# A change to a kernel

A Trainium2 kernel in Tile for eight cores. Each change is traced through the code before it is run; then its result is given, and at the end why.

## The inputs

From the reference program:

~~~python
kernel_name = 'mk_conv_attn_hybrid_d2_conv_nhwc256_r2_bd814d'
~~~

The reference program's inputs, by name, type and shape, before any split over the cores:

~~~text
x: bfloat16 [4, 32, 32, 128]
L0_conv_Wq: bfloat16 [128, 128]
L0_conv_Wk: bfloat16 [128, 128]
L0_conv_Wv: bfloat16 [128, 128]
L0_conv_w_lr: bfloat16 [128]
L0_conv_w_forget: bfloat16 [128]
L0_conv_w_eta: bfloat16 [128]
L0_conv_w1_0: bfloat16 [128, 256]
L0_conv_w2_0: bfloat16 [256, 128]
L0_conv_w1_1: bfloat16 [128, 256]
L0_conv_w2_1: bfloat16 [256, 128]
L1_attn_Wt: bfloat16 [128, 32]
L1_attn_Wx: bfloat16 [128, 32]
L1_attn_bh: bfloat16 [32]
L1_attn_Wa: bfloat16 [32, 1]
L1_attn_ba: bfloat16 [1]
L1_ffn_Wr: bfloat16 [128, 8]
L1_ffn_br: bfloat16 [8]
L1_ffn_ln_g: bfloat16 [8, 128]
L1_ffn_ln_b: bfloat16 [8, 128]
L1_ffn_W1: bfloat16 [8, 128, 512]
L1_ffn_b1: bfloat16 [8, 512]
L1_ffn_W2: bfloat16 [8, 512, 128]
L1_ffn_b2: bfloat16 [8, 128]
~~~

## The kernel

This version passes the check below. Parts that the changes do not touch are left out, as marked.

~~~python
import contextlib
import math
import ml_dtypes
import numpy as np
import concourse.bass as bass
from concourse import mybir
AF = mybir.ActivationFunctionType
ALU = mybir.AluOpType
AX = mybir.AxisListType
BF = mybir.dt.bfloat16
F32 = mybir.dt.float32
PSUM = bass.MemoryType.PSUM
GC1 = math.sqrt(2.0 / math.pi)
GA = 0.044715
NT = 32
NEG = -30000.0
def input_shard_spec():
    return {"x": (("core_a", "core_b"), None, None, None)}
def _consts():
    p = np.arange(128)
    g4 = (p[:, None] // 4 == p[None, :] // 4).astype(np.float32) / 4.0
    lg = np.zeros((128, 4, 128), np.float32)
# ... lines 23 to 30 left out
    s = np.arange(160)
    band = ((p[:, None] <= s[None, :]) & (s[None, :] <= p[:, None] + 31)).astype(np.float32)
    cb = np.concatenate([eye, band], axis=1).astype(ml_dtypes.bfloat16)
    msk = np.zeros((2, 128, 32, 4), np.float32)
    for t in range(128):
        for r in range(32):
# ... lines 37 to 39 left out
            if t + o >= 144:
                msk[1, t, r, 3] = NEG
    return cf, cb, msk.reshape(2, 128, 128)
def kernel(tc, ins, outs):
    nc = tc.nc
    pe, ve, ac, gp, sp = nc.tensor, nc.vector, nc.scalar, nc.gpsimd, nc.sync
# ... lines 46 to 57 left out
    def powr(out, in_, pre, e):
        n = in_.shape[0]
        if e not in ph_:
            ph_[e] = cst.tile([128, 8], F32, name="pw%d" % len(ph_))
            gp.memset(ph_[e][:], e)
        if pre is not None:
            ve.tensor_scalar(out, in_, pre[0], None, pre[1])
            in_ = out
        gp.tensor_tensor(out, in_, ph_[e][0:n, 0 : in_.shape[1]], ALU.pow)
    def mm(out, lhsT, rhs, start, stop, skip=False):
        return pe.matmul(out, lhsT, rhs, start=start, stop=stop, skip_group_check=skip)
    with tc.tile_pool(name="cst", bufs=1) as cst:
        eyef = cst.tile([128, 128], F32, name="eyef")
        eyeb = cst.tile([128, 128], BF, name="eyeb")
        band = cst.tile([128, 160], BF, name="band")
        g4 = cst.tile([128, 128], F32, name="g4")
        lg = cst.tile([128, 4, 128], F32, name="lg")
        ind = cst.tile([128, 8, 32], F32, name="ind")
        maskt = cst.tile([128, 32, 4], BF, name="maskt")
        xall = cst.tile([128, 8, 128], BF, name="xall")
        xv = xf.rearrange("(j p) c -> p j c", p=128)
        wkx = cst.tile([128, 131], BF, name="wkx")
        wq = cst.tile([128, 128], BF, name="wq")
        wv = cst.tile([128, 128], BF, name="wv")
        w10 = cst.tile([128, 256], BF, name="w10")
        a_w = cst.tile([128, 2, 128], BF, name="a_w")
        b_w = cst.tile([128, 256], BF, name="b_w")
        d_w = cst.tile([128, 2, 128], BF, name="d_w")
        glp = cst.tile([64, 32, 2, 32], BF, name="glp")
        dum = cst.tile([1, 4], F32, name="dum")
        ve.memset(dum[:], 0.0)
        ac.activation(dum[0:1, 0:1], dum[0:1, 1:2], AF.Gelu_apprx_tanh)
        sp.dma_start(out=xall[:, 0:4, :], in_=xv[:, 0:4, :])
        ac.dma_start(out=xall[:, 4:8, :], in_=xv[:, 4:8, :])
        gp.dma_start(out=eyeb[:], in_=cb_d[:, 0:128])
        sp.dma_start(out=g4[:], in_=cf_d[:, 0:128])
        ac.dma_start(out=wkx[:, 0:128], in_=ins["L0_conv_Wk"][:, :])
# ... lines 95 to 97 left out
        ac.dma_start(out=wv[:], in_=ins["L0_conv_Wv"][:, :])
# ... lines 99 to 102 left out
        sp.dma_start(out=d_w[:], in_=ins["L0_conv_w2_1"].rearrange("(c p) d -> p c d", p=128))
        gp.memset(glp[:], 0.0)
        xown = cst.tile([128, 2, 2, 128], BF, name="xown")
        xnat = cst.tile([128, 4, 128], BF, name="xnat")
        xwin = cst.tile([128, 5, 128], BF, name="xwin")
        wt4 = cst.tile([128, 32], BF, name="wt4")
        wx4 = cst.tile([128, 32], BF, name="wx4")
        bh4 = cst.tile([128, 1], BF, name="bh4")
        wabd = cst.tile([128, 4], BF, name="wabd")
        w1 = cst.tile([128, 8, 512], BF, name="w1")
        w2 = cst.tile([128, 8, 4, 128], BF, name="w2")
        wr_b = cst.tile([128, 8], BF, name="wr_b")
        br_b = cst.tile([1, 8], BF, name="br_b")
        lngb = cst.tile([8, 2, 128], BF, name="lngb")
        b1r = cst.tile([32, 128], BF, name="b1r")
        b2r = cst.tile([8, 128], BF, name="b2r")
        onesr = cst.tile([1, 128], BF, name="onesr")
# ... lines 120 to 139 left out
        hm = cst.tile([64, 1], F32, name="hm")
# ... lines 141 to 154 left out
        ktok = cst.tile([128, 8, 128], BF, name="ktok")
        kT = cst.tile([128, 1024], BF, name="kT")
        kaT = cst.tile([128, 32, 32], BF, name="kaT")
        nvT = cst.tile([128, 1024], BF, name="nvT")
        xnT = cst.tile([128, 1024], BF, name="xnT")
        gnsb = cst.tile([128, 2], F32, name="gnsb")
        coef = lambda n, w=32: cst.tile([128, w], F32, name=n)
        sT, omf, eta, b2, rb2, soe, ooe = (coef(n) for n in ("sT", "omf", "eta", "b2", "rb2", "soe", "ooe"))
        al, bpre, rb = coef("al", 33), coef("bpre", 33), coef("rb", 33)
        kbT = cst.tile([128, 1024], BF, name="kbT")
        kvbT = cst.tile([128, 1024], BF, name="kvbT")
        cc_ = cst.tile([128, 8, 32], F32, name="cc")
        c2 = cst.tile([128, 8, 32], F32, name="c2")
        every = [cst.tile([128, 8, 256], BF, name="every%d" % i) for i in range(2)]
        mine = [cst.tile([128, 2, 128], BF, name="mine%d" % i) for i in range(2)]
        fws = cst.tile([128, 4, 256], BF, name="fws")
        w1g = cst.tile([128, 8, 512], BF, name="w1g")
        gT = cst.tile([128, 8], F32, name="gT")
        bT = cst.tile([128, 8], BF, name="bT")
        ABT0 = cst.tile([128, 2, 256], BF, name="ABT0")
        DT0 = cst.tile([128, 256], BF, name="DT0")
        xwT = cst.tile([128, 544], BF, name="xwT")
        qraw = cst.tile([128, 5, 128], F32, name="qraw")
        qs = cst.tile([128, 5], F32, name="qs")
        qr = cst.tile([128, 5], F32, name="qr")
        gp.memset(qs[:], 1.0)
        ks31 = cst.tile([64, 128], BF, name="ks31")
        qtok = cst.tile([128, 5, 128], BF, name="qtok")
        v32 = lambda t: t[:].rearrange("p (t i) -> p t i", i=32)
        bc = lambda c, a, n: c[:, a : a + n, None].to_broadcast([128, n, 32])
        with tc.tile_pool(name="su", bufs=1) as su, tc.tile_pool(name="sups", bufs=1, space=PSUM) as sups:
            st = su.tile([128, 2, 6], F32, name="st")
            pxt = []
            for h in range(2):
                p = sups.tile([128, 512], BF, name="pxt%d" % h)
# ... lines 190 to 193 left out
            mv = su.tile([128, 2], F32, name="mv")
            ve.bn_aggr(mv[:], st[:])
            m2 = su.tile([128, 1], F32, name="m2")
            ve.tensor_tensor(m2[:], mv[:, 0:1], mv[:, 0:1], ALU.mult)
            ve.tensor_tensor(mv[:, 1:2], mv[:, 1:2], m2[:], ALU.add)
            pg = sups.tile([128, 2], F32, name="pg", tag="ps", bufs=1)
            mm(pg[:], g4[:], mv[:], True, True)
            gm = su.tile([128, 2], F32, name="gm")
            ve.tensor_copy(gm[:], pg[:])
            gm2 = su.tile([128, 1], F32, name="gm2")
            ve.tensor_tensor(gm2[:], gm[:, 0:1], gm[:, 0:1], ALU.mult)
            gv = su.tile([128, 1], F32, name="gv")
# ... lines 206 to 210 left out
            p0 = sups.tile([128, 512], F32, name="pv", tag="pv", bufs=1)
            p1_ = sups.tile([128, 256], F32, name="pkt", tag="pkt", bufs=1)
# ... lines 213 to 218 left out
            th = su.tile([128, 8, 3], F32, name="th")
            ss = su.tile([128, 8], F32, name="ss")
            pw = sups.tile([128, 8, 3], F32, name="pw")
            pks = []
            for h in range(2):
                pk = sups.tile([128, 4, 128], F32, name="pk%d" % h)
# ... lines 225 to 231 left out
            sq = su.tile([128, 4, 128], F32, name="sq")
            ac.activation(sq[:], pks[0][:], AF.Square)
            ve.reduce_sum(ss[:, 0:4], sq[:], AX.X)
            sq1 = su.tile([128, 128], F32, name="sq1")
            for j in range(4):
                ac.activation(sq1[:], pks[1][:, j, :], AF.Square, accum_out=ss[:, 4 + j : 5 + j])
            ac.activation(th[:], pw[:], AF.Tanh, scale=0.5)
            rs = su.tile([128, 8], F32, name="rs")
            e0 = su.tile([128, 32], F32, name="e0")
            e1 = su.tile([128, 32], F32, name="e1")
            zer = su.tile([128, 32], F32, name="zer")
            ret = su.tile([128, 32], F32, name="ret")
# ... lines 244 to 247 left out
            def scaled(eng, b):
                s8, c8 = slice(8 * b, 8 * b + 8), slice(256 * b, 256 * b + 256)
                return [
                    lambda: eng.tensor_tensor(kaT[:, s8, :], v32(kT)[:, s8, :], bc(al, 8 * b, 8), ALU.mult),
                    lambda: eng.tensor_tensor(v32(kbT)[:, s8, :], v32(kT)[:, s8, :], bc(rb, 8 * b, 8), ALU.mult),
                    lambda: eng.tensor_tensor(nvT[:, c8], nvT[:, c8], kT[:, c8], ALU.add),
                    lambda: eng.tensor_tensor(v32(kvbT)[:, s8, :], v32(nvT)[:, s8, :], bc(rb, 8 * b, 8), ALU.mult),
                ]
            pco = sups.tile([128, 4, 24], F32, name="pco", tag="ps", bufs=1)
# ... lines 257 to 259 left out
            for h in range(2):
                pv = sups.tile([128, 512], F32, name="pv", tag=("pv", "pxt0")[h], bufs=1)
# ... lines 262 to 266 left out
            def ktok_(h):
                ve.tensor_tensor(ktok[:, 4 * h : 4 * h + 4, :], pks[h][:], rs[:, 4 * h : 4 * h + 4, None].to_broadcast([128, 4, 128]), ALU.mult)
                pkt = sups.tile([128, 512], BF, name="pkt", tag="pkt", bufs=1)
                for j in range(4):
                    pe.transpose(pkt[:, 128 * j : 128 * j + 128], ktok[:, 4 * h + j, :], eyeb[:])
                ac.activation(kT[:, 512 * h : 512 * h + 512], pkt[:], AF.Copy)
            with tc.manual_schedule(engines={mybir.EngineType.DVE, mybir.EngineType.Activation}):
                for h in range(2):
# ... lines 275 to 287 left out
                indb = cst.tile([128, 8, 32], F32, name="indb")
                eb = cst.tile([128, 8, 32], F32, name="eb")
                fb = cst.tile([128, 8, 32], F32, name="fb")
                mm_ = cst.tile([128, 8, 32], F32, name="mm_")
                gp.tensor_copy(eb[:], eta[:, None, :].to_broadcast([128, 8, 32]))
                gp.tensor_copy(fb[:], omf[:, None, :].to_broadcast([128, 8, 32]))
                gp.memset(eb[:, :, 0:1], 0.0)
                gp.memset(fb[:, :, 0:1], 0.0)
                gp.tensor_tensor(indb[:], ind[:], bpre[:, None, 1:33].to_broadcast([128, 8, 32]), ALU.mult)
                ve.reciprocal(rb[:], bpre[:])
                ve.tensor_tensor(ret[:], bpre[:, 0:32], rb[:, 1:33], ALU.mult)
# ... lines 299 to 308 left out
                ve.tensor_tensor_scan(f2(cc_), f2(fb), f2(mm_), 0.0, ALU.mult, ALU.add)
                ve.tensor_tensor(f2(c2), f2(cc_), f2(indb), ALU.subtract)
        ET = mybir.EngineType
        with (
            tc.tile_pool(name="sc", bufs=1) as sc,
            tc.tile_pool(name="scps", bufs=1, space=PSUM) as scps,
            tc.manual_schedule(engines={ET.PE, ET.Activation, ET.DVE, ET.Pool}),
        ):
            gc = sc.tile([128, 8, 1024], BF, name="gc")
            hist = sc.tile([128, 8, 256], BF, name="hist")
            def tk(shape):
                return scps.tile(shape, F32, name="tk", tag="tk", bufs=3)
            def glp_piece(b):
                t0 = 2 * b + 1
                n = min(2, NT - t0)
                pgl = tk([64, 2, 32])
                for t in range(t0, t0 + n):
                    for c in range(2):
                        mm(pgl[32 * c : 32 * c + 32, t - t0, :], kT[:, 32 * t - 32 : 32 * t], kT[:, 32 * t : 32 * t + 32], True, True)
                def fin():
                    for c in range(2):
                        rw = slice(32 * c, 32 * c + 32)
                        ve.tensor_tensor(
                            glp[rw, t0 : t0 + n, c, :], pgl[rw, 0:n, :], bpre[rw, t0 : t0 + n, None].to_broadcast([32, n, 32]), ALU.mult
                        )
                return fin
            def gram_piece(j, a, n):
                pgc = tk([128, 8, 32])
                mm(pgc[:, 0:n, :].rearrange("p a b -> p (a b)"), kT[:, 128 * j : 128 * j + 128], kT[:, 32 * a : 32 * (a + n)], True, True)
                raw = sc.tile([128, 8, 32], F32, name="graw", tag="graw", bufs=2)
                ac.activation(raw[:, 0:n, :], pgc[:, 0:n, :], AF.Copy)
                gp.tensor_tensor(
                    gc[:, j, 32 * a : 32 * (a + n)].rearrange("p (a b) -> p a b", b=32),
                    raw[:, 0:n, :],
                    c2[:, j, a - 1 : a + n - 1, None].to_broadcast([128, n, 32]),
                    ALU.mult,
                )
            pieces = []
            for t0 in range(0, NT, 8):
                for j in range(8):
                    a = max(t0, 4 * j + 2)
                    if a < t0 + 8:
                        pieces.append((j, a, t0 + 8 - a))
            npiece = 0
            ks = sc.tile([128, 8, 128], BF, name="ks")
            ABT, DT = ABT0, DT0
            A, B, D = a_w[:], b_w[:], d_w[:]
            vA = scps.tile([128, 256], F32, name="vA")[:]
            vB = scps.tile([128, 256], F32, name="vB")[:]
            def newpa():
                return scps.tile([128, 64], F32, name="pa", tag="pa", bufs=1)
            def pa_prefetch(pa, t):
                nh = (t - 2) // 4 + 1 if t >= 2 else 0
                ops = []
                for c in range(2):
                    o = pa[:, 32 * c : 32 * c + 32]
                    ops.append((o, w10[:, 128 * c : 128 * c + 128], kaT[:, t, :], c == 0, t == 0 and c == 1, True))
                for j in range(nh):
                    rows = 32 * ((t - 2) % 4 + 1) if j == nh - 1 else 128
                    for c in range(2):
                        o = pa[:, 32 * c : 32 * c + 32]
                        ops.append((o, hist[0:rows, j, 128 * c : 128 * c + 128], gc[0:rows, j, 32 * t : 32 * t + 32], False, False, True))
                return [lambda a=a: mm(*a) for a in ops]
            def st_(shape, name, dt=BF, bufs=2):
                return sc.tile(shape, dt, name=name, tag=name, bufs=bufs)
            K3 = 1.0 / (3 * GA)
            KAP = 6.0 * GC1 * GA
            npiece = 0
            wn = [128, 128, 128, 128, 32]
            def query(k):
                w = k // 3
                n, cols = wn[w], slice(128 * w, 128 * w + wn[w])
                if k % 3 == 2:
                    sq1 = sc.tile([128, 128], F32, name="sq1", tag="sq1", bufs=2)
                    return lambda: ac.activation(sq1[0:n, :], qraw[0:n, w, :], AF.Square, accum_out=qs[0:n, w : w + 1])
                p = tk([128, 128])
                if k % 3 == 0:
                    mm(p[:, 0:n], xwin[0:n, w, :], eyeb[0:n, 0:n], True, True)
                    return lambda: ac.activation(xwT[:, cols], p[:, 0:n], AF.Identity, bias=gnsb[:, 1:2], scale=gnsb[:, 0:1])
                mm(p[0:n, :], xwT[:, cols], wq[:], True, True)
                return lambda: ac.activation(qraw[0:n, w, :], p[0:n, :], AF.Copy)
            def query_norm():
                gp.tensor_scalar(qs[:], qs[:], 1e-24, 0.0, ALU.max, ALU.add)
                powr(qr[:], qs[:], None, -0.5)
            def query_scale(w):
                n = wn[w]
                gp.tensor_scalar(qtok[0:n, w, :], qraw[0:n, w, :], qr[0:n, w : w + 1], 0.0, ALU.mult, ALU.add)
            qpool = {15: [query_norm]}
            for w in range(5):
                qpool[17 + w] = [lambda w=w: query_scale(w)]
            pool_extra = [f for b in range(1, 4) for f in scaled(gp, b)]
            pa = newpa()
            for f in pa_prefetch(pa, 0):
                f()
            flat = lambda x: x if len(x.shape) == 2 else x.rearrange("p a b -> p (a b)")
            todo = lambda n: tail.pop(n)() if n in tail else None
            tail = {}
            U = {"A": flat(A), "B": B, "D": flat(D)}
            us = sc.tile([128, 256], F32, name="us", tag="us", bufs=2)
            gp.tensor_scalar(us[:], U["D"], ooe[:, 0:1], 0.0, ALU.mult, ALU.add)
            vD = None
            for t in range(NT):
                tok = slice(32 * t, 32 * t + 32)
                last = t == NT - 1
                rs_ = (t + 1) % 8 == 0
                if last:
                    xst = contextlib.ExitStack()
                    outs_ = [every[0][:], every[1][:]]
                    col = xst.enter_context(tc.collective(replica_groups=[list(range(8))], shared_outs=outs_, sems=2))
                    def send(i):
                        col.remote_dma_broadcast_einops(
                            every[i][:], mine[i][:].rearrange("p a b -> p (a b)"), remote_sem=col.sems[i], repeat="R p f -> S p R f"
                        )
                g0 = st_([128, 64], "g0")
                ac.activation(g0[:], pa[:], AF.Gelu_apprx_tanh)
                y0 = st_([128, 64], "y0", F32)
                ac.activation(y0[:], pa[:], AF.Square)
                todo("gram")
                if t % 8 == 0 and t:
                    for v in (vA, vB):
                        ac.activation(v, v, AF.Copy, scale=bpre[:, t : t + 1])
                p1 = scps.tile([128, 32], F32, name="ph", tag="ph", bufs=1)
                mm(p1[:], eyeb[:], kbT[:, tok], True, False)
                for c in range(2):
                    mm(p1[:], U["A"][:, 128 * c : 128 * c + 128], g0[:, 32 * c : 32 * c + 32], False, c == 1)
                h1 = st_([128, 32], "h1")
                ve.tensor_scalar(h1[:], p1[:], b2[:, t : t + 1], None, ALU.mult)
                z0 = st_([128, 64], "z0", F32)
                ve.scalar_tensor_tensor(z0[:], y0[:], 1.0 / GA, pa[:], ALU.add, ALU.mult)
                v0 = st_([128, 64], "v0", F32)
                ve.scalar_tensor_tensor(v0[:], y0[:], K3, g0[:], ALU.add, ALU.mult)
                q0 = st_([128, 64], "q0", F32)
                ve.tensor_scalar(q0[:], v0[:], -0.5 * KAP, 0.5, ALU.mult, ALU.add)
                if last:
                    pf = tk([128, 256])
                    for j in range(8):
                        n = 128 if j < 7 else 96
                        mm(pf[:], ks[0:n, j, :], hist[0:n, j, :], j == 0, j == 7)
                    hc = bass.ds(half * 128, 128)
                    fpre = sc.tile([128, 128], F32, name="fpre")
                    ve.scalar_tensor_tensor(fpre[:], w10[:, hc], al[:, 32:33], pf[:, hc], ALU.mult, ALU.add)
                    ve.tensor_scalar(fpre[:], fpre[:], 0.25, None, ALU.mult)
                t1 = tk([32, 256])
                for c in range(2):
                    mm(t1[:, 128 * c : 128 * c + 128], g0[:, 32 * c : 32 * c + 32], eyeb[:], True, True)
                todo("Atr")
                g0t = st_([32, 256], "g0t")
                ac.activation(g0t[:], t1[:], AF.Copy)
                t0 = st_([128, 64], "t0", F32)
                ac.activation(t0[:], z0[:], AF.Tanh, scale=GC1 * GA)
                pb = scps.tile([128, 64], F32, name="pc", tag="pc", bufs=1)
                for c in range(2):
                    mm(pb[:, 32 * c : 32 * c + 32], U["B"][:, 128 * c : 128 * c + 128], h1[:], True, True)
                g1 = st_([128, 64], "g1")
                ac.activation(g1[:], pb[:], AF.Gelu_apprx_tanh)
                y1 = st_([128, 64], "y1", F32)
                ac.activation(y1[:], pb[:], AF.Square)
                todo("Btr")
                todo("Dtr")
                todo("DTc")
                p2 = scps.tile([128, 32], F32, name="ph", tag="ph", bufs=1)
                mm(p2[:], eyeb[:], kvbT[:, tok], True, False)
                for c in range(2):
                    mm(p2[:], U["A"][:, 128 * c : 128 * c + 128], g0[:, 32 * c : 32 * c + 32], False, False)
                for c in range(2):
                    mm(p2[:], U["D"][:, 128 * c : 128 * c + 128], g1[:, 32 * c : 32 * c + 32], False, c == 1)
                v1 = st_([128, 64], "v1", F32)
                ve.scalar_tensor_tensor(v1[:], y1[:], K3, g1[:], ALU.add, ALU.mult)
                z1 = st_([128, 64], "z1", F32)
                ve.scalar_tensor_tensor(z1[:], y1[:], 1.0 / GA, pb[:], ALU.add, ALU.mult)
                t1_ = st_([128, 64], "t1_", F32)
                ac.activation(t1_[:], z1[:], AF.Tanh, scale=GC1 * GA)
                if "ABTc" in tail:
                    ABT = tail["ABTc"]()
                AT, BT = ABT[:, 0, :], ABT[:, 1, :]
                tg = tk([32, 512])
                for c in range(2):
                    mm(tg[:, 128 * c : 128 * c + 128], g1[:, 32 * c : 32 * c + 32], eyeb[:], True, True)
                mm(tg[:, 384:512], h1[:], eyeb[:], True, True)
                pre = []
                if not last:
                    npa = newpa()
                    pre = pa_prefetch(npa, t + 1)
                for f in pre[: min(6, max(2, len(pre) - 2))]:
                    f()
                dh2 = st_([128, 32], "dh2")
                ve.tensor_scalar(dh2[:], p2[:], soe[:, t : t + 1], None, ALU.mult)
                q1 = st_([128, 64], "q1", F32)
                ve.tensor_scalar(q1[:], v1[:], -0.5 * KAP, 0.5, ALU.mult, ALU.add)
                d0 = st_([128, 64], "d0")
                ve.scalar_tensor_tensor(d0[:], t0[:], -1.0, q0[:], ALU.add, ALU.mult)
                pd1 = scps.tile([128, 64], F32, name="pc", tag="pc", bufs=1)
                for c in range(2):
                    mm(pd1[:, 32 * c : 32 * c + 32], DT[:, 128 * c : 128 * c + 128], dh2[:], True, True)
                p3 = scps.tile([128, 32], F32, name="ph", tag="ph", bufs=1)
                mm(p3[:], eyeb[:], dh2[:], True, False)
                mm(tg[:, 256:384], dh2[:], eyeb[:], True, True)
                gdh = st_([32, 512], "gdh")
                ac.activation(gdh[:], tg[:], AF.Copy)
                pd = tk([64, 128])
                mm(pd[:], d0[:], eyeb[:], True, True)
                d0t = st_([64, 128], "d0t")
                ac.activation(d0t[:], pd[:], AF.Identity, bias=bpre[0:64, t : t + 1], scale=bpre[0:64, t : t + 1])
                late = 2 if len(pre) > 2 else 0
                for f in pre[6 : len(pre) - late]:
                    f()
                fin = glp_piece(t) if t < 16 else None
                e1_ = st_([128, 64], "e1_", F32)
                ve.scalar_tensor_tensor(e1_[:], t1_[:], -1.0, q1[:], ALU.add, ALU.mult)
                da1 = st_([128, 64], "da1")
                ve.scalar_tensor_tensor(da1[:], e1_[:], 1.0, pd1[:], ALU.add, ALU.mult)
                for c in range(2):
                    mm(p3[:], BT[:, 128 * c : 128 * c + 128], da1[:, 32 * c : 32 * c + 32], False, c == 1)
                dh1 = st_([128, 32], "dh1")
                ve.tensor_copy(dh1[:], p3[:])
                if fin:
                    fin()
                th_ = tk([32, 256])
                for c in range(2):
                    mm(th_[:, 128 * c : 128 * c + 128], da1[:, 32 * c : 32 * c + 32], eyeb[:], True, True)
                hd = st_([32, 256], "hd")
                ac.activation(hd[:], th_[:], AF.Copy, scale=rb2[0:32, t : t + 1])
                pd0 = scps.tile([64, 128], F32, name="pc", tag="pc", bufs=1)
                for c in range(2):
                    mm(pd0[32 * c : 32 * c + 32, :], dh1[:], AT[:, 128 * c : 128 * c + 128], True, True)
                td = tk([32, 128])
                mm(td[:], dh1[:], eyeb[:], True, True)
                dh1t = st_([32, 128], "dh1t")
                ac.activation(dh1t[:], td[:], AF.Copy)
                da0 = st_([64, 128], "da0", BF, 4)
                ve.tensor_tensor(da0[:], pd0[:], d0t[:], ALU.mult)
                for o, i in loads[2 * t : 2 * t + 2] if t < NT - 1 else loads[2 * t :]:
                    sp.dma_start(out=o, in_=i)
                for c in range(0 if last else 2):
                    sp.dma_start(
                        out=hist[32 * (t % 4) : 32 * (t % 4) + 32, t // 4, 128 * c : 128 * c + 128],
                        in_=da0[32 * c : 32 * c + 32, :],
                    )
                new = {n: st_([128, 256], "w" + n) for n in "ABD"}
                def upd(v, name):
                    w = new[name]
                    if last:
                        i = "0ABD".index(name)
                        ve.scalar_tensor_tensor(w[:, 0:128], U[name][:, hc], ooe[:, t : t + 1], v[:, hc], ALU.mult, ALU.add)
                        ve.tensor_scalar(mine[i // 2][:, i % 2, :], w[:, 0:128], bpre[:, 32:33], 0.25, ALU.mult, ALU.mult)
                        return
                    ve.scalar_tensor_tensor(w[:], U[name], ooe[:, t : t + 1], v, ALU.mult, ALU.add)
                pgd = tk([128, 256])
                for c in range(2):
                    mm(pgd[:, 128 * c : 128 * c + 128], gdh[:, 128 * c : 128 * c + 128], gdh[:, 256:384], True, True)
                if last:
                    wD = new["D"]
                    ve.tensor_tensor(wD[:, 0:128], us[:, hc], pgd[:, hc], ALU.add)
                    ve.tensor_scalar(mine[1][:, 1, :], wD[:, 0:128], bpre[:, 32:33], 0.25, ALU.mult, ALU.mult)
                for f in pre[len(pre) - late :] if late else []:
                    f()
                qfin = query(t) if t < 15 else None
                for c in range(2):
                    mm(vA[:, 128 * c : 128 * c + 128], g0t[:, 128 * c : 128 * c + 128], dh1t[:], t == 0 and c == 0, False, True)
                upd(vA, "A")
                if not last:
                    vds = st_([128, 256], "vds", F32)
                    ac.activation(vds[:], pgd[:], AF.Copy)
                    if qfin:
                        qfin()
                    gp.tensor_tensor(new["D"][:], us[:], vds[:], ALU.add)
                if last:
                    pfl = tk([128, 128])
                    mm(pfl[:], ks31[:], da0[:], True, True)
                    ve.tensor_tensor(mine[0][:, 0, :], fpre[:], pfl[:], ALU.add)
                    send(0)
                if not last:
                    mm(npa[:], da0[:], glp[:, t + 1].rearrange("p a b -> p (a b)"), False, True, True)
                mm(vB, gdh[:, 384:512], hd[:], t == 0, False, True)
                upd(vB, "B")
                if last:
                    send(1)
                    for i in range(2):
                        col.wait_inc(col.sems[i], 16, acquire=[every[i][:]])
                    xst.close()
                tail = {}
                if not last:
                    if vD is None:
                        nvD = vds
                    else:
                        nvD = st_([128, 256], "vD", F32)
                        gp.tensor_tensor(nvD[:], vD[:], vds[:], ALU.add)
# ... lines 596 to 615 left out
                    def tr(p, n, i, new=new):
                        for c in range(2):
                            mm(p[:, 256 * i + 128 * c : 256 * i + 128 * c + 128], new[n][:, 128 * c : 128 * c + 128], eyeb[:], True, True)
                    DT = st_([128, 256], "DT")
                    def Dtr(hold=hold, tr=tr):
                        hold["D"] = tk([128, 256])
                        tr(hold["D"], "D", 0)
                    def DTc(DT=DT, hold=hold, t=t, rs_=rs_):
                        ac.activation(DT[:], hold["D"][:], AF.Copy, scale=b2[:, t + 1 : t + 2])
                    def Atr(tr=tr, hold=hold):
                        hold["p"] = tk([128, 512])
                        tr(hold["p"], "A", 0)
                    def Btr(tr=tr, hold=hold):
                        tr(hold["p"], "B", 1)
                    ABn = st_([128, 2, 256], "ABT")
                    def ABTc(ABn=ABn, hold=hold):
                        ac.activation(ABn[:].rearrange("p a b -> p (a b)"), hold["p"][:], AF.Copy)
                        return ABn
                    tail = {"DTc": DTc, "Dtr": Dtr, "Atr": Atr, "Btr": Btr, "ABTc": ABTc}
                    if npiece < len(pieces) and (t + 1) % 8:
                        tail["gram"] = lambda a=pieces[npiece]: gram_piece(*a)
                        npiece += 1
                    pa = npa
                U = new
        rest(tc, nc, locals())
def rest(tc, nc, L):
    pe, ve, ac, gp, sp = nc.tensor, nc.vector, nc.scalar, nc.gpsimd, nc.sync
    ET = mybir.EngineType
    powr = L["powr"]
    mm, ins, outs, cst = L["mm"], L["ins"], L["outs"], L["cst"]
# ... lines 646 to 648 left out
    NW = 544
    npow = cst.tile([128, 5], F32, name="npow")
    gp.memset(npow[:], -0.5)
    def rpow(out, var, eps):
        gp.tensor_scalar(out, var, eps, 0.0, ALU.add, ALU.add)
        gp.tensor_tensor(out, out, npow[:, 0 : out.shape[1]], ALU.pow)
# ... lines 655 to 658 left out
    with (
        tc.tile_pool(name="r", bufs=1) as r,
        tc.tile_pool(name="rps", bufs=1, space=PSUM) as rps,
        tc.manual_schedule(engines={ET.PE}),
        contextlib.ExitStack() as front,
    ):
        front.enter_context(tc.manual_schedule(engines={ET.Activation, ET.DVE, ET.Pool}))
        big = lambda shape=(128, 512), dt=F32: rps.tile(list(shape), dt, name="big", tag="big", bufs=4)
        acc_ = lambda shape=(128, 512), dt=F32: rps.tile(list(shape), dt, name="acc_", tag="acc_", bufs=3)
        one = lambda shape=(128, 512), dt=F32: rps.tile(list(shape), dt, name="one", tag="one", bufs=1)
        sb = lambda shape, name, dt=F32: r.tile(shape, dt, name=name)
# ... lines 670 to 694 left out
        for g in range(4):
            mm(pN[g // 2][:, g % 2, :], eyeb[:], xnat[:, g, :], g % 2 == 0, False, True)
        for w in range(5):
            n = wn[w]
            mm(pX[w], eyeb[0:n, 0:n], xwin[0:n, w, :], w in (0, 2), False, True)
        for w in range(4):
            gp.memset(ads[w][:, 5:8, :], 0.0)
# ... lines 702 to 711 left out
        def batch_sum(i, eng):
            ev = every[i // 2]
            s2 = sb([128, 4, 128], "s2%d" % i)
            eng.tensor_tensor(s2[:], ev[:, 0:4, i % 2, :], ev[:, 4:8, i % 2, :], ALU.add)
            eng.tensor_tensor(fws[:, i, :].rearrange("p (a b) -> p a b", a=2), s2[:, 0:2, :], s2[:, 2:4, :], ALU.add)
            return fws[:, i, :]
        def gain(e, eng):
            eng.tensor_scalar(w1g[:, e, :], w1[:, e, :], gT[:, e : e + 1], (1.0 + 1e-5) ** -0.5, ALU.mult, ALU.mult)
        W10 = fws[:, 0, :]
        A = batch_sum(1, ve)
        B = batch_sum(2, ve)
        D = batch_sum(3, gp)
# ... lines 724 to 726 left out
        def mlp_up(W, src, name, order):
            g = sb([128, 2, NW], name, BF)
            for a, b, c in order:
                p = big([128, 272])
                mm(p[:], W[:, 128 * c : 128 * c + 128], src[:, a:b], True, True)
                ac.activation(g[:, c, a:b], p[:], AF.Gelu_apprx_tanh)
            return g
        by_c = [(a, b, c) for c in range(2) for a, b in splits]
        by_s = [(a, b, c) for a, b in splits for c in range(2)]
        g0 = mlp_up(W10, qT, "mg0", by_c)
        h1 = sb([128, NW], "mh1", BF)
        ph = []
        for a, b in splits:
            p = big([128, 272])
            mm(p[:], eyeb[:], qT[:, a:b], True, False)
            ph.append(p)
        for (a, b), p in zip(splits, ph):
            for c in range(2):
                mm(p[:], A[:, 128 * c : 128 * c + 128], g0[:, c, a:b], False, c == 1)
            ve.tensor_copy(h1[:, a:b], p[:])
        g1 = mlp_up(B, h1, "mg1", by_s)
# ... lines 748 to 750 left out
        for w in range(5):
            mm(pX[w], h1[:, wcol[w]], eyeb[:], False, False, True)
        for g in range(4):
            mm(pN[g // 2][:, g % 2, :], h1[:, ncol[g]], eyeb[:], False, False, True)
        dcol = lambda c: D[:, 128 * c : 128 * c + 128]
        for w in (0, 1, 2, 3, 4):
            for c in range(2):
                mm(pX[w], g1[:, c, wcol[w]], dcol(c), False, c == 1, True)
        for g in range(4):
            for c in range(2):
                mm(pN[g // 2][:, g % 2, :], g1[:, c, ncol[g]], dcol(c), False, False, True)
        st = sb([128, 5, 6], "st2")
        rsd = sb([128, 5], "rsd")
# ... lines 764 to 774 left out
        for w in (2, 0, 3, 1, 4):
            n = wn[w]
            if w in (2, 3):
                ac.activation(xlw[0:n, w, :], pX[w], AF.Identity, bias=nmr[0:n, w : w + 1], scale=rsd[0:n, w : w + 1])
            else:
                ve.tensor_scalar(xlw[0:n, w, :], pX[w], mv[0:n, w, 0:1], rsd[0:n, w : w + 1], ALU.subtract, ALU.mult)
            k = w // 2 if w < 4 else 1
            pe.transpose(pxl[k][:, 128 * w - 256 * k : 128 * w - 256 * k + n], xlw[0:n, w, :], eyeb[0:n, 0:n])
        ac.activation(xlT[:, 0:256], pxl[0][:], AF.Copy)
# ... lines 784 to 791 left out
        kk = sb([128, 160], "kk", BF)
        ve.tensor_scalar(qp[:, 31:159], pqa[:], L["bh4"][:, 0:1], None, ALU.add)
        ac.activation(kk[:], pka[:], AF.Copy)
        R = 192
        H = sb([128, 32, R], "H", BF)
        T = sb([128, 32, 128], "T", BF)
        pe_ = big([128, 32, 4])
        mm(f3(pe_[:]), eyeb[:], f3(L["maskt"][:]), True, False, True)
        pbb = big([128, 32])
        for e in range(8):
# ... lines 802 to 804 left out
        def sub_ap(t, off, dims):
            a = t[:]
            return bass.AP(a.tensor, a.offset + off, [list(a.ap[0])] + dims)
        def hadd(eng, r0, n):
            dst = sub_ap(H, r0 * (R + 1), [[R + 1, n], [32, 5], [1, 32]])
            i0 = sub_ap(qp, r0, [[1, n], [32, 5], [1, 32]])
            i1 = sub_ap(kk, r0, [[1, n], [32, 5], [0, 32]])
            eng.tensor_tensor(dst, i0, i1, ALU.add)
        with tc.manual_schedule(engines={ET.Activation, ET.DVE, ET.Pool}):
            for r0, n, eng in ((0, 2, ve), (2, 2, ve), (4, 4, gp), (8, 4, ve), (12, 4, ve), (16, 4, gp), (20, 4, ve), (24, 4, gp), (28, 4, ve)):
                hadd(eng, r0, n)
                ac.activation(T[:, r0 : r0 + n, :], H[:, r0 : r0 + n, 31:159], AF.Tanh)
                for q in range(r0, r0 + n):
                    mm(pe_[:, q, :], T[:, q, :], L["wabd"][:], False, q == 31, True)
            ve.tensor_tensor(b1f[:], pbb[:], b1s[:], ALU.add)
        pP = one([128, 4, 128])
        pcol = [slice(16 + 256 * (i // 2) + i % 2, 16 + 256 * (i // 2) + 256, 2) for i in range(4)]
        for i in range(4):
            mm(pP[:, i, :], eyeb[:], xown[:, i // 2, i % 2, :], i == 0, False, True)
            mm(pP[:, i, :], h1[:, pcol[i]], eyeb[:], False, False, True)
            for c in range(2):
                mm(pP[:, i, :], g1[:, c, pcol[i]], dcol(c), False, False, True)
        es = contextlib.ExitStack()
        es.enter_context(tc.manual_schedule(engines={ET.Activation, ET.DVE, ET.Pool}))
        mx = sb([128, 4], "mx")
        ve.reduce_max(mx[:], pe_[:].rearrange("p r g -> p g r"), AX.X)
        em = sb([128, 32, 4], "em")
        ve.tensor_tensor(em[:], pe_[:], mx[:, None, :].to_broadcast([128, 32, 4]), ALU.subtract)
        exs = sb([128, 32, 4], "exs")
        ac.activation(f3(exs[:]), f3(em[:]), AF.Exp)
# ... lines 835 to 840 left out
        for g in (0, 1, 3, 2):
            if g == 2:
                tmp = sb([128, 5, 32], "adt")
                gp.tensor_tensor(tmp[:], exs[:, None, :, g].to_broadcast([128, 5, 32]), bandv, ALU.mult)
                gp.tensor_scalar(ads[g][:, 0:5, :], tmp[:], rsm[:, g : g + 1], 0.0, ALU.mult, ALU.add)
            else:
                ve.scalar_tensor_tensor(
                    ads[g][:, 0:5, :], exs[:, None, :, g].to_broadcast([128, 5, 32]), rsm[:, g : g + 1], bandv, ALU.mult, ALU.mult
                )
        ats = {}
        for g in (0, 1, 3, 2):
# ... lines 852 to 855 left out
            if g % 2 == 0:
                ac.activation(at[:], pat[:], AF.Copy)
            else:
                ve.tensor_copy(at[:], pat[:])
            ats[g] = at
        for w in (0, 1, 3, 2):
            for b in range(2):
                mm(pN[w // 2][:, w % 2, :], ats[w][:, b, :], xlw[:, w + b, :], False, b == 1, True)
        st3 = sb([128, 4, 6], "st3")
        mv3 = sb([128, 4, 2], "mv3")
# ... lines 866 to 877 left out
        for w in range(4):
            for g in range(2):
                dst = pP[64 * (w % 2) : 64 * (w % 2) + 64, 2 * (w // 2) + g, :]
                for b in range(2):
                    mm(dst, ats[w][:, b, g::2], xlw[:, w + b, :], False, False, True)
        warm = big()
        for i in range(5):
# ... lines 885 to 888 left out
        for h in range(2):
            for g in range(2):
                G = 2 * h + g
                if h == 1:
                    ac.activation(xn[:, G, :], pN[h][:, g, :], AF.Identity, bias=nm3[:, G : G + 1], scale=r12[:, G : G + 1])
                else:
                    ve.tensor_scalar(xn[:, G, :], pN[h][:, g, :], mv3[:, G, 0:1], r12[:, G : G + 1], ALU.subtract, ALU.mult)
        for G in (0, 2, 1, 3):
# ... lines 897 to 911 left out
        def up(it, c):
            e, hv = items[it]
            n = 256 * len(hv)
            p = big([128, 512])
            mm(p[:, 0:n], w1g[:, e, 128 * c : 128 * c + 128], xnTb[:, 256 * hv[0] : 256 * hv[0] + n], True, True)
            h = r.tile([128, n], BF, name="h", tag="h%d" % n, bufs=8)
            ac.activation(h[:], p[:, 0:n], AF.Gelu, bias=b1f[:, 4 * e + c : 4 * e + c + 1])
            return h
        def sets(it):
            return [i for i in range(4) if i // 2 in items[it][1]]
        acc6 = sb([128, 4, 128], "acc6")
        def gather(it, po, acc):
            e = items[it][0]
            nacc = acc6 if e >= 6 else r.tile([128, 4, 128], F32, name="acc", tag="acc", bufs=2)
            for i in sets(it):
                dst = omine[i // 2][:, i % 2, :] if e == 7 else nacc[:, i, :]
                if acc is None:
                    ve.tensor_scalar(dst, po[:, i, :], weP[:, i, e : e + 1], None, ALU.mult)
                else:
                    ve.scalar_tensor_tensor(dst, po[:, i, :], weP[:, i, e : e + 1], acc[:, i, :], ALU.mult, ALU.add)
            return nacc
        with tc.manual_schedule(engines={ET.Activation}):
            hs = [up(0, c) for c in range(4)]
# ... lines 935 to 941 left out
            def router_in():
                px1 = big()
                for G in range(4):
                    pe.transpose(px1[:, 128 * G : 128 * G + 128], x1[:, G, :], eyef[:])
                ve.tensor_copy(x1h[:], px1[:])
                ve.tensor_tensor(x1l[:], px1[:], x1h[:], ALU.subtract)
            def router():
                plg = big([128, 4, 8])
                for i in range(4):
                    mm(plg[:, i, :], x1h[:, pair[i]], L["wr_b"][:], True, False)
                    mm(plg[:, i, :], x1l[:, pair[i]], L["wr_b"][:], False, True)
                ve.tensor_tensor(lo[:], plg[:], brs[:, None, :].to_broadcast([128, 4, 8]), ALU.add)
                for g in range(4):
                    ve.max(m8[:, g, :], lo[:, g, :])
                ve.tensor_tensor(mid[:], f3(m8[:, :, 0:1]), f3(m8[:, :, 1:2]), ALU.add)
                ve.scalar_tensor_tensor(u[:], mid[:, :, None].to_broadcast([128, 4, 8]), -0.5, lo[:], ALU.mult, ALU.add)
                ve.tensor_tensor(sel[:], lo[:], m8[:, :, 1:2].to_broadcast([128, 4, 8]), ALU.is_ge)
            router_in()
            acc = None
            for it, (e, hv) in enumerate(items):
                nhs = []
                po = acc_([128, 4, 128])
                if it == 6:
                    fin = contextlib.ExitStack()
                    col = fin.enter_context(
                        tc.collective(replica_groups=[list(range(8))], shared_outs=[allo[0][:], allo[1][:]], sems=2)
                    )
# ... lines 969 to 987 left out
                if it == 2:
                    for i in range(4):
                        mm(pP[:, i, :], weT[:, 128 * i : 128 * i + 128], L["b2r"][:], False, True, True)
                    na = r.tile([128, 4, 128], F32, name="acc", tag="acc", bufs=2)
                    ve.tensor_tensor(na[:], pP[:], acc[:], ALU.add)
# ... lines 993 to 1009 left out
~~~

## The check

Each version is built for the chip and then run in the instruction-level simulator with its race detector on. The run must end, and the outputs must be finite and agree with the reference within bounds. A version can fail by a data race, a semaphore race, a deadlock, NaN or inf, wrong values, a read of memory that it has not written, or a refusal by the build. The simulator fills memory that was never written with NaN and refuses most reads of bytes that still belong to an earlier tile. Tile gives a tile its slot at its first write; tiles of one tag take their slots in the order in which the code first writes them, while other ready work may be reordered; a deadlock over slots is found when the kernel is built. The race detector takes semaphore waits and drains, with what follows from them, as order. Queue order serves between TensorE's matmuls and transposes, except in the row-tile case below; on another engine it does not order a compute instruction's write after an earlier compute instruction's read, whatever the distance. It also counts as data races, when nothing orders them, two engines on one PSUM bank and 32-partition quadrant, reads included; two matmuls from different row tiles of one tiling mode into one bank and quadrant; and two Pool instructions in which different Q7 cores both read or both write the same 16 partitions, the cores being counted from each operand's start partition. A wait on an engine's compute instruction covers its earlier compute instructions. Most reads of SBUF or PSUM bytes last written under another tensor's name are refused, padding included.

## Change 1, to the kernel above

~~~diff
--- before.py
+++ after.py
@@ -318,13 +318,13 @@
             hist = sc.tile([128, 8, 256], BF, name="hist")
             def tk(shape):
                 return scps.tile(shape, F32, name="tk", tag="tk", bufs=3)
-            def glp_piece(b):
+            def glp_piece(b, npa):
                 t0 = 2 * b + 1
                 n = min(2, NT - t0)
-                pgl = tk([64, 2, 32])
+                pgl = npa[0:64, 64:128].rearrange("p (a b) -> p a b", b=32)
                 for t in range(t0, t0 + n):
                     for c in range(2):
-                        mm(pgl[32 * c : 32 * c + 32, t - t0, :], kT[:, 32 * t - 32 : 32 * t], kT[:, 32 * t : 32 * t + 32], True, True)
+                        mm(pgl[32 * c : 32 * c + 32, t - t0, :], kT[:, 32 * t - 32 : 32 * t], kT[:, 32 * t : 32 * t + 32], False, True, True)
                 def fin():
                     for c in range(2):
                         rw = slice(32 * c, 32 * c + 32)
@@ -356,7 +356,7 @@
             vA = scps.tile([128, 256], F32, name="vA")[:]
             vB = scps.tile([128, 256], F32, name="vB")[:]
             def newpa():
-                return scps.tile([128, 64], F32, name="pa", tag="pa", bufs=1)
+                return scps.tile([128, 128], F32, name="pa", tag="pa", bufs=1)
             def pa_prefetch(pa, t):
                 nh = (t - 2) // 4 + 1 if t >= 2 else 0
                 ops = []
@@ -397,7 +397,7 @@
             for w in range(5):
                 qpool[17 + w] = [lambda w=w: query_scale(w)]
             pool_extra = [f for b in range(1, 4) for f in scaled(gp, b)]
-            pa = newpa()
+            pa = newpa()[:, 0:64]
             for f in pa_prefetch(pa, 0):
                 f()
             flat = lambda x: x if len(x.shape) == 2 else x.rearrange("p a b -> p (a b)")
@@ -420,9 +420,9 @@
                             every[i][:], mine[i][:].rearrange("p a b -> p (a b)"), remote_sem=col.sems[i], repeat="R p f -> S p R f"
                         )
                 g0 = st_([128, 64], "g0")
-                ac.activation(g0[:], pa[:], AF.Gelu_apprx_tanh)
+                ac.activation(g0[:], pa, AF.Gelu_apprx_tanh)
                 y0 = st_([128, 64], "y0", F32)
-                ac.activation(y0[:], pa[:], AF.Square)
+                ac.activation(y0[:], pa, AF.Square)
                 todo("gram")
                 if t % 8 == 0 and t:
                     for v in (vA, vB):
@@ -434,7 +434,7 @@
                 h1 = st_([128, 32], "h1")
                 ve.tensor_scalar(h1[:], p1[:], b2[:, t : t + 1], None, ALU.mult)
                 z0 = st_([128, 64], "z0", F32)
-                ve.scalar_tensor_tensor(z0[:], y0[:], 1.0 / GA, pa[:], ALU.add, ALU.mult)
+                ve.scalar_tensor_tensor(z0[:], y0[:], 1.0 / GA, pa, ALU.add, ALU.mult)
                 v0 = st_([128, 64], "v0", F32)
                 ve.scalar_tensor_tensor(v0[:], y0[:], K3, g0[:], ALU.add, ALU.mult)
                 q0 = st_([128, 64], "q0", F32)
@@ -487,7 +487,8 @@
                 mm(tg[:, 384:512], h1[:], eyeb[:], True, True)
                 pre = []
                 if not last:
-                    npa = newpa()
+                    npa_ = newpa()
+                    npa = npa_[:, 0:64]
                     pre = pa_prefetch(npa, t + 1)
                 for f in pre[: min(6, max(2, len(pre) - 2))]:
                     f()
@@ -512,7 +513,7 @@
                 late = 2 if len(pre) > 2 else 0
                 for f in pre[6 : len(pre) - late]:
                     f()
-                fin = glp_piece(t) if t < 16 else None
+                fin = glp_piece(t, npa_) if t < 16 else None
                 e1_ = st_([128, 64], "e1_", F32)
                 ve.scalar_tensor_tensor(e1_[:], t1_[:], -1.0, q1[:], ALU.add, ALU.mult)
                 da1 = st_([128, 64], "da1")
@@ -578,7 +579,7 @@
                     ve.tensor_tensor(mine[0][:, 0, :], fpre[:], pfl[:], ALU.add)
                     send(0)
                 if not last:
-                    mm(npa[:], da0[:], glp[:, t + 1].rearrange("p a b -> p (a b)"), False, True, True)
+                    mm(npa, da0[:], glp[:, t + 1].rearrange("p a b -> p (a b)"), False, True, True)
                 mm(vB, gdh[:, 384:512], hd[:], t == 0, False, True)
                 upd(vB, "B")
                 if last:
~~~

### Trace

1. The diff, hunk by hunk.
 - `glp_piece(b, npa)`: `pgl` stops being a `tk` tile and becomes columns 64:128 of rows 0:64 of the `pa` tile passed in. Its matmuls go from start True to start False, stop True, skip True.
 - `newpa`: shape [128, 64] becomes [128, 128] F32, tag `pa`, bufs 1.
 - First `pa`: a view `[:, 0:64]` of a tile.
 - `g0`, `y0`, `z0`: `pa[:]` becomes `pa`.
 - `npa_ = newpa()`, `npa = npa_[:, 0:64]`.
 - `glp_piece(t, npa_)`.
 - Last matmul of the group: `npa[:]` becomes `npa`.

2. Shapes and names. A [128, 128] F32 row is 512 bytes, and PSUM tiles are padded to a 2 KiB bank, so `pa` still takes one bank. `npa_[0:64, 64:128]` rearranged with b=32 gives [64, 2, 32], the old shape of `pgl`. `pgl[32 * c : 32 * c + 32, t - t0, :]` is then [32, 32], and `pgl[rw, 0:n, :]` is [32, n, 32]. Slicing an access pattern again is already done with `vA[:, 128 * c : ...]`, where `vA` is `scps.tile(...)[:]`. That line also shows a view outliving the tile's own Python name. `pa` as [128, 64] matches `g0`, `y0` and `z0`. `npa_` exists whenever `t < 16`, since `last` is t = 31. Lines 596 to 615 are left out; nothing is assumed about them.

3. Does start False leave `pgl` accumulating on stale data? The Trainium skill's PSUM page says a first matmul clears the written-bits over the whole 2 KiB bank on the quadrants it writes, and a later one without the flag overwrites where the bit is clear. In `pa_prefetch` the op for c = 0 has start `c == 0`, an output of 128 partitions, and so clears all four quadrants of the bank, columns 64:128 included.
 - t = 0: `pre = pa_prefetch(npa, 1)` has nh = 0 and 2 ops; `pre[: min(6, max(2, 0))]` issues both before `glp_piece(0, npa_)`.
 - t = 1: nh = 1, 4 ops; the slice is `pre[:2]`, the starting op is in it, and `pre[6:2]` is empty.
 - t = 15: nh = (16-2)//4+1 = 4, 10 ops; 6 go first, `pre[6:8]` next, then the piece, with 2 late.
 The starting op always precedes the piece on the PE queue, so `pgl` begins with clear bits.

4. Do the four matmuls of the piece disturb one another? Bits go by quadrant and column. Outputs are (quadrant 0, 64:96), (quadrant 1, 64:96), (quadrant 0, 96:128), (quadrant 1, 96:128): four distinct cells, each overwritten once. None has the start flag, so none clears the running sum in columns 0:64. Had start True been kept, quadrants 0 and 1 of that sum would have lost their bits; it was not kept. At t = 15, t0 = 31 and n = 1, so two cells are written and `pgl[rw, 0:1, :]` reads just those.

5. Does the running sum suffer from the wider tile? Later `pa` matmuls write columns 0:32 and 32:64, where bits were set by the kaT ops, and `mm(npa, da0[:], glp[:, t + 1]...)` adds to columns 0:64. The piece sets bits only in columns 64:128. The sum is unaltered, and `g0`, `y0`, `z0` read only 0:64, all written.

6. Row tiles in one bank. The piece's operands are `kT[:, ...]`: K = 128 from partition 0. `hist[0:rows, ...]` and `da0[:]` (K = 64) also start at partition 0. Every matmul into this bank starts at row 0, so two different row tiles of one mode do not occur; queue order holds among them.

7. Bank conflict: `fin` on DVE reads `pgl` in quadrants 0 and 1 while PE still has `late` ops and the `da0` matmul for the same bank. What orders them? The late ops follow `pgd` on PE, and their own operands (`hist`, `gc`) do not bring in `fin`. They go into the same tile as `pgl`, however, and Tile serializes any same-bank pair of two engines within a tensor. `fin` stands before the late ops in program order, so they get a wait on it. Before `fin`, its dependency on the piece's matmuls is a plain read after write; `pre[6:...]` precedes the piece on PE and is covered by the same wait. The `da0` matmul is ordered twice: `da0` is a DVE instruction after `fin`, and a wait on it covers the earlier one.

8. `fin` (DVE read) against `g0` of the next trip (ACT read) in the same bank: reads count too. `g0` reads what the `da0` matmul wrote; that matmul waits for `da0`, which is after `fin`. The chain `fin`, `da0`, matmul, `g0` is closed.

9. Can the new wait form a cycle? PE late ops wait for `fin`; `fin` needs the piece's matmuls, `bpre`, and DVE reaching it after `dh1`. `dh1` needs `p3`, whose matmuls with `da1` precede the late ops on PE; `da1` needs `pd1`, also earlier. All of it is earlier in program order, so the wait is met.

10. Slot of `pa`, one buffer. `newpa()` in trip t is first written by `pre[0]`, after `g0`, `y0` and `z0` of that trip have been issued, and after `fin` of trip t-1. All accessors of the old tile precede, so the slot frees.

11. The sequence of `tk` tiles, three buffers, loses one tile for t < 16. For a trip with gram and query the order is gram, t1, p, D, tg, pd, th_, td, pgd, query. Each needs one of the three slots free, the first to come free being that of the tile named:
 - D needs gram, read by `raw`; tg needs t1, read by `g0t`.
 - pd needs D, read by `DTc`; th_ needs p, read by `ABTc`, called before `tg`.
 - td needs tg, read by `gdh`; pgd needs pd, read by `d0t`; query needs th_, read by `hd`.
 - Next trip: gram needs td (`dh1t`), t1 needs pgd (`vds`), p needs query (`qfin`).
 Every reader is issued before the new first write. Trip 0 (t1, tg, pd, th_, td, pgd, query) and trip 8 (no gram) come out likewise: th_ needs t1 in the former, D needs the query tile in the latter. From t = 16 the sequence is unchanged.

12. Values in `glp`. `fin` at t writes `glp` 2t+1 and 2t+2 from the same product scaled by the same `bpre`; t = 0 supplies index 1 before its `da0` matmul reads `glp[:, 1]`. Each DVE multiply has one PSUM input and one SBUF input, and at most one tensor input may come from PSUM.

13. Weighing. No wrong bit, slot cycle or unordered access follows from the printed lines. The riskiest new access is the DVE read of `pgl` in a bank that PE keeps filling; it is closed by the same-tensor bank dependency for the late ops and by `da0` for the last matmul. The forecast is a pass, with a bank conflict as the remaining doubt.

Verdict before the run: it passes the check (chance of passing: 87 in 100).

### Result

The version passed the check.

## Why change 1 passed

A near version was refused by the build:

~~~text
ValueError: Not enough space for pool "scps" with 18 kb per partition, max_allocated=0 in MemoryType.PSUM. There was 8 banks left
Pool allocated at kernel.py:354
~~~

From that version to this one (the hunks that bear on the fault; 6 others are left out):

~~~diff
--- before.py
+++ after.py
@@ -319,13 +319,11 @@
             def tk(shape):
                 return scps.tile(shape, F32, name="tk", tag="tk", bufs=3)
-            def ex():
-                return scps.tile([128, 128], F32, name="ex", tag="ex", bufs=1)
-            def glp_piece(b):
+            def glp_piece(b, npa):
                 t0 = 2 * b + 1
                 n = min(2, NT - t0)
-                pgl = ex()[0:64, 0:64].rearrange("p (a b) -> p a b", b=32)
+                pgl = npa[0:64, 64:128].rearrange("p (a b) -> p a b", b=32)
                 for t in range(t0, t0 + n):
                     for c in range(2):
-                        mm(pgl[32 * c : 32 * c + 32, t - t0, :], kT[:, 32 * t - 32 : 32 * t], kT[:, 32 * t : 32 * t + 32], True, True)
+                        mm(pgl[32 * c : 32 * c + 32, t - t0, :], kT[:, 32 * t - 32 : 32 * t], kT[:, 32 * t : 32 * t + 32], False, True, True)
                 def fin():
                     for c in range(2):
@@ -359,5 +357,5 @@
             vB = scps.tile([128, 256], F32, name="vB")[:]
             def newpa():
-                return scps.tile([128, 64], F32, name="pa", tag="pa", bufs=1)
+                return scps.tile([128, 128], F32, name="pa", tag="pa", bufs=1)
             def pa_prefetch(pa, t):
                 nh = (t - 2) // 4 + 1 if t >= 2 else 0
@@ -384,5 +382,5 @@
                     sq1 = sc.tile([128, 128], F32, name="sq1", tag="sq1", bufs=2)
                     return lambda: ac.activation(sq1[0:n, :], qraw[0:n, w, :], AF.Square, accum_out=qs[0:n, w : w + 1])
-                p = ex()
+                p = tk([128, 128])
                 if k % 3 == 0:
                     mm(p[:, 0:n], xwin[0:n, w, :], eyeb[0:n, 0:n], True, True)
~~~

The place most likely to break is PSUM space and the written-bits of a shared bank. The printed tags of `scps` need `tk` 3, `vA` 1, `vB` 1, `pa` 1, `ph` 1 and `pc` 1, which is 8 banks. The PSUM page gives 8 banks of 2 KiB per partition, and each PSUM tile is padded to a bank.

The near version added tag `"ex"` with `bufs=1`, used by `pgl = ex()[0:64, 0:64]...` and by `p = ex()`. That makes 9 banks, the message's 18 kb against "8 banks left".

The passing version takes `p = tk([128, 128])` and puts `pgl` in `npa[0:64, 64:128]`. Widening `newpa` to [128, 128] F32 makes 512 bytes, inside the bank `pa` already holds.

Sharing the bank makes the flag decide the values. By the PSUM page a starting matmul clears the bits of the whole bank on the quadrants it writes. With `True, True` the piece would have cleared the bits of the `pa` sum in quadrants 0 and 1, and later adds there would overwrite (not run). `False, True, True` avoids that. The `kaT` op with `c == 0`, issued earlier, already cleared the bits of columns 64:128, so the piece overwrites there. Tile's same-bank ordering within a tensor separates `fin` from the later PE writes.

On a chip. No chip run of this version is shown, and a pass in the simulator leaves that open.

The trace in hindsight. The forecast was right. Steps 3 and 4 decided it: the starting `kaT` op precedes the piece (2 of 2, 2 of 4 and 6 of 10 ops issued first at t = 0, 1 and 15), and the four outputs are separate quadrant and column cells. Step 7 closed the bank conflict with `fin`; step 11's slots come free when recounted. Step 2 kept `pa` at one bank but did not add up the pool, which is full at 8; the near version's refusal shows that this total was the tight limit. The pass settles, for the simulator, the doubt left in step 13 about a bank conflict.

To carry over. When a PSUM tile moves into spare columns of another tile's bank to save a bank, in quadrants where that tile's sum is still being added to, add up the pool's banks, and check that one starting matmul precedes all other writes there and that the moved matmuls carry no start flag.
